# A change to a kernel

A Trainium2 kernel in raw Bass. Each change is traced through the code before it is run; then its result is given, and at the end why.

## The inputs

From the reference program:

~~~python
kernel_name = 'mk_recurrent_d2_jaxref_r4_91b905'
~~~

The reference program's inputs, by name, type and shape:

~~~text
L0_attn_x: float32 [4, 2048, 256]
L0_attn_w_qkv: float32 [768, 256]
L0_attn_w_out: float32 [256, 256]
L0_attn_b_out: float32 [256]
L0_ffn_gate_w: float32 [16, 256]
L0_ffn_We1: float32 [16, 127, 256]
L0_ffn_be1: float32 [16, 127]
L0_ffn_We3: float32 [16, 127, 256]
L0_ffn_be3: float32 [16, 127]
L0_ffn_We2: float32 [16, 255, 128]
L0_ffn_be2: float32 [16, 255]
L0_ffn_Ws1: float32 [255, 256]
L0_ffn_bs1: float32 [255]
L0_ffn_Ws3: float32 [255, 256]
L0_ffn_bs3: float32 [255]
L0_ffn_Ws2: float32 [255, 256]
L0_ffn_bs2: float32 [255]
L1_attn_W_q: float32 [256, 256]
L1_attn_W_k: float32 [256, 256]
L1_attn_W_v: float32 [256, 256]
L1_attn_W_o: float32 [256, 256]
L1_attn_gn_weight: float32 [256]
L1_attn_gn_bias: float32 [256]
L1_ffn_w_gate: float32 [704, 256]
L1_ffn_w_up: float32 [704, 256]
L1_ffn_w_down: float32 [256, 704]
~~~

## The kernel

This version passes the check below. Parts that the changes do not touch are left out, as marked.

~~~python
# ... lines 1 to 4 stand in the diff
ALU = mybir.AluOpType
ACT = mybir.ActivationFunctionType
AX = mybir.AxisListType.X
F32, F16, BF16, I32 = mybir.dt.float32, mybir.dt.float16, mybir.dt.bfloat16, mybir.dt.int32
P = 128
D = 256
C = D // P
BATCH, SEQ = 4, 2048
TOK = BATCH * SEQ
TILES = TOK // P
TB = SEQ // P
G = 4
GROUPS = TILES // G
H, DH = 16, 16
E, TOPK = 16, 2
INTER = 127
SINTER = 255
# ... lines 22 to 26 left out
FF = 704
FFC = -(-FF // P)
BLK = 16
SUB = 64
SUBS = P // SUB
RC = SUBS * C * SUB
CW = C * 2 * DH
Y_SCALE, ST_SCALE = 2.0 ** -4, 2.0 ** -8
WS = 64.0
EPS_LN, EPS_T, EPS_DEN, EPS_GN = 1e-5, 1e-6, 1e-6, 1e-5
LAG = 2
EXPERT_TILES = 2
# ... lines 39 to 42 left out
PACK = {}
# ... lines 44 to 48 left out
PACKQ = {"q": (0, D), "out": (D, D)}
# ... lines 50 to 52 left out
BIAS = {"e": (0, E * EB), "s13": (E * EB, 2 * SINTER), "s2": (E * EB + 2 * SINTER, OUTW),
# ... lines 54 to 57 left out
PACK1 = {}
_at = 0
for _name, _n in (("kv", 2 * D), ("q", D), ("out", D)):
    PACK1[_name] = (_at, _n)
    _at += _n
PACK1W = _at
GUW = C * 2 * 2 * FF
LATE = GUW + (2 * FF // P + FFC) * D
class Tile:
    def __init__(self, n, slot, pair, slot4=None):
        self.n, self.slot, self.pair, self.slot4 = n, slot, pair, slot4
def done4(t):
    return t.n + 5
def done(t):
    return t.n + (LAG + 1)
def prev(t):
    return t.n + LAG
def free(t):
    return t.n + 1
def landed(t):
    return 16 * t.pair + 16
def slot_free(t):
    return 16 * t.pair
def pipeline(eng, count, stages, slots=LAG, head=None):
# ... lines 82 to 84 left out
        for skew, stage in stages:
# ... lines 86 to 97 left out
        step(None, s)
def unrolled(count, stages, slots=LAG):
    depth = max(skew for skew, _ in stages)
    for s in range(count + depth):
# ... lines 102 to 107 stand in the diff
        self.nc, self.name, self.used = nc, name, []
        self.callback(self.clear)
    def clear(self):
        if self.used:
            self.nc.clear_and_free_semaphores(self.used)
            self.nc.all_engine_barrier()
    def sb(self, name, shape, dt=F32):
        return self.enter_context(self.nc.sbuf_tensor(f"{self.name}_{name}", shape, dt))
    def sem(self, name):
        self.used.append(self.nc.alloc_semaphore(name=f"{self.name}_{name}"))
        return self.used[-1]
    def sems(self, names):
        return [self.sem(n) for n in names.split()]
    def slot_sems(self, name):
        return [self.sem(f"{name}{u}") for u in range(LAG)]
def prime(eng, *sems):
    for s in sems:
        eng.sem_inc(s, LAG)
def through(eng, passed):
    eng.sem_inc(passed, 1)
# ... lines 128 to 133 left out
class SplitWeights:
    def __init__(self, ph, loads, jobs, stages=None):
        self.loads, self.jobs = loads, jobs
        self.stages = stages or [ph.sb(f"stage{n}", list(src.shape)) for n, (src, _, _) in enumerate(jobs)]
        self.landed_at = [ph.sem(f"stage{n}") for n in range(len(jobs))]
        self.const, self.hi, self.lo = ph.sems("wconst whi wlo")
    def sp_load(self, sp):
        for stage, ready, (src, _, _) in zip(self.stages, self.landed_at, self.jobs):
            sp.dma_start(stage[:], src).then_inc(ready, 16)
        for dst, src in self.loads:
            sp.dma_start(dst, src).then_inc(self.const, 16)
    def wait_constants(self, eng):
        eng.wait_ge(self.const, 16 * len(self.loads))
    def act_split(self, act):
        for stage, ready, (_, hi, _) in zip(self.stages, self.landed_at, self.jobs):
            act.wait_ge(ready, 16)
            act.activation(hi, stage[:], ACT.Copy, scale=WS).then_inc(self.hi, 1)
    def dve_split(self, dve):
        for n, (stage, (_, hi, lo)) in enumerate(zip(self.stages, self.jobs)):
            dve.wait_ge(self.hi, n + 1)
            dve.scalar_tensor_tensor(lo, stage[:], WS, hi, ALU.mult, ALU.subtract).then_inc(self.lo, 1)
    def wait_split(self, eng):
        eng.wait_ge(self.lo, len(self.jobs))
def as_float32(xT):
    return xT[:].rearrange("p t c m -> p t (c m)").bitcast(F32)
def token_groups(ap):
# ... lines 160 to 269 stand in the diff
    def __init__(self, ph, name, width, scale, work=None, rstep=None):
        self.width, self.blocks, self.scale_out = width, width // BLK, scale
        sb = lambda n, w, dt=F32: ph.sb(f"{name}_{n}", [P, LAG, w], dt)
        self.amax, self.step = sb("amax", self.blocks + 1), sb("step", self.blocks + 1)
        self.val = sb("val", width)
        self.big = sb("big", width, BF16)
        if rstep is None:
            own = sb("rstep", self.blocks)
            rstep = [own[:, u] for u in range(LAG)]
        self.rstep = rstep
        self.own_work = work is not None
        self.work = [self.val[:, u] if work is None else work[u % len(work)] for u in range(LAG)]
        self.work_free = prev if self.own_work and len(work) == 1 else free
        (self.am, self.st, self.rs, self.v, self.mg, self.up, self.q, self.xq, self.hi, self.lo, self.filled) = (
            ph.sem(f"{name}_{n}") for n in "amax step rstep v magic up q xq hi lo filled".split())
    def b3(self, a):
        return a.rearrange("p (b r) -> p b r", r=BLK)
    def wide(self, a):
        return a.unsqueeze(2).to_broadcast([P, self.blocks, BLK])
    def prime_act(self, act):
        prime(act, self.hi, self.mg)
    def prime_dve(self, dve):
        prime(dve, self.am, self.st, self.rs, self.v, self.up, self.q, self.xq)
        dve.memset(self.amax[:], 0.0).then_inc(self.filled, 1)
        dve.wait_ge(self.filled, 1)
    def prime_low(self, eng):
        prime(eng, self.lo)
    def dve_amax(self, dve, t, src):
        dve.tensor_reduce(self.amax[:, t.slot, 0:self.blocks], self.b3(src), AX, ALU.max,
                          apply_absolute_value=True).then_inc(self.am, 1)
    def dve_step(self, dve, t):
        u = t.slot
        dve.wait_ge(self.am, done(t))
        dve.tensor_scalar(self.step[:, u], self.amax[:, u], 1 / 6, 1e-12, ALU.mult, ALU.max).then_inc(self.st, 1)
    def dve_reciprocal(self, dve, t):
        u = t.slot
        dve.wait_ge(self.st, done(t))
        dve.reciprocal(self.rstep[u], self.step[:, u, 0:self.blocks]).then_inc(self.rs, 1)
# ... lines 308 to 316 left out
    def act_magic(self, act, t):
        u = t.slot
        act.wait_ge(self.v, done(t))
        act.wait_ge(self.q, free(t))
        act.activation(self.big[:, u], self.work[u], ACT.Abs, scale=self.MAGIC).then_inc(self.mg, 1)
    def dve_round(self, dve, t):
        u = t.slot
        dve.wait_ge(self.mg, done(t))
        dve.scalar_tensor_tensor(self.work[u], self.big[:, u], self.LEAST, self.work[u],
                                 ALU.max, ALU.subtract).then_inc(self.up, 1)
    def dve_grid(self, dve, t):
        u = t.slot
        dve.wait_ge(self.up, done(t))
        dve.scalar_tensor_tensor(self.work[u], self.big[:, u], self.LEAST, self.work[u],
                                 ALU.max, ALU.subtract).then_inc(self.q, 1)
    def dve_value(self, dve, t):
# ... lines 333 to 336 left out
        dve.tensor_tensor(self.b3(self.val[:, u]), self.b3(self.work[u]), self.wide(self.step[:, u, 0:self.blocks]),
                          ALU.mult).then_inc(self.xq, 1)
    def act_hi(self, act, t, out):
        act.wait_ge(self.xq, done(t))
        act.activation(out, self.shaped(t, out), ACT.Copy, scale=self.scale_out).then_inc(self.hi, 1)
    def low(self, eng, t, hi, lo):
        eng.wait_ge(self.hi, done(t))
        if self.scale_out == 1:
            eng.tensor_tensor(lo, self.shaped(t, hi), hi, ALU.subtract).then_inc(self.lo, 1)
        else:
            eng.scalar_tensor_tensor(lo, self.shaped(t, hi), self.scale_out, hi, ALU.mult, ALU.subtract).then_inc(self.lo, 1)
    def shaped(self, t, like):
        v = self.val[:, t.slot]
# ... lines 350 to 355 stand in the diff
    STEPS = GU_STEPS + DN_TILES
    WIN = 2
    def __init__(self, ph, ps, w_dram, ident, GU, DN):
        self.w_dram, self.ident = w_dram, ident
        self.win = ph.sb("win", [P, self.WIN, FF])
# ... lines 361 to 363 left out
        self.fq = Quant(ph, "fq", FF, WS)
        self.s_win = [ph.sem(f"win{n}") for n in range(self.STEPS)]
        self.s_turn, self.s_evac = ph.sems("wturn wevac")
        self.bank = ps[:, 7, :].bitcast(F16)
        self.groups = []
        for part in range(2):
# ... lines 370 to 374 left out
        both = 2 * FF // P
        for at, src, cs in ((0, self.dn_hi, range(0, 4)), (4, self.dn_hi, range(4, 8)), (8, self.dn_hi, range(8, both)),
                            (both, self.dn_lo, range(0, 3)), (both + 3, self.dn_lo, range(3, FFC))):
# ... lines 378 to 385 left out
    def sp_load(self, sp, n):
        if n >= self.WIN:
            sp.wait_ge(self.fq.v, LAG + n - self.WIN + 1)
        sp.dma_start(self.win[:, n % self.WIN], self.w_dram[:, n * FF:(n + 1) * FF]).then_inc(self.s_win[n], 16)
# ... lines 390 to 401 left out
    def dve_round(self, dve, n):
        t = self.tile(n)
        self.fq.dve_round(dve, t)
        self.fq.dve_grid(dve, t)
        self.fq.dve_value(dve, t)
    def dve_low(self, dve, n):
        self.fq.low(dve, self.tile(n), self.part16(n, 0), self.part16(n, 1))
    def act_magic(self, act, n):
        self.fq.act_magic(act, self.tile(n))
    def act_hi(self, act, n):
# ... lines 412 to 417 left out
    def pe_turn(self, pe, n):
        pe.wait_ge(self.fq.lo, LAG + (self.GU_STEPS if n < self.gu_groups else self.STEPS))
        if n:
            pe.wait_ge(self.s_evac, n)
        for k, tile in enumerate(self.groups[n][1]):
            ins = pe.transpose(self.bank[:, k * P:(k + 1) * P], tile, self.ident[:])
        ins.then_inc(self.s_turn, 1)
    def act_evacuate(self, act, n):
        dst, tiles = self.groups[n]
        act.wait_ge(self.s_turn, n + 1)
        src = self.bank[:, 0:len(tiles) * P]
# ... lines 429 to 472 stand in the diff
                            ins = split3(pe, bank, (x[:, c], x[:, C + c]), (GU[:, c, 0, cols], GU[:, c, 1, cols]),
                                         c == 0, c == C - 1)
# ... lines 475 to 543 stand in the diff
    EARLY = 3 * TILES // 4
    with Phase(nc, "front") as ph:
        weights = SplitWeights(ph, loads, jobs)
        xin = ph.sb("xin", [P, 4, G, D])
        stats = ph.sb("stats", [P, LAG, G, 6])
        mv = ph.sb("mv", [P, LAG, G, 2])
        ve, away, rstd, shift = (ph.sb(n, [P, LAG, G]) for n in ("ve", "away", "rstd", "shift"))
        xn = ph.sb("xn", [P, LAG, G, D])
        x16 = ph.sb("x16", [P, 4, G, 2 * D], F16)
# ... lines 553 to 559 left out
        m1, m2, a, b, w1, w2 = (ph.sb(n, [P, TILES]) for n in ("m1", "m2", "a", "b", "w1", "w2"))
# ... lines 561 to 567 left out
        s_xin, s_store = ([ph.sem(f"{n}{u}") for u in range(4)] for n in ("xin", "store"))
# ... lines 569 to 577 left out
        block = ph.enter_context(nc.Block())
        x_groups = token_groups(x_dram)
        half = lambda t, h: xT_all[:, t.n * G + 2 * h:t.n * G + 2 * h + 2].rearrange("p k c m -> p (k c m)")
# ... lines 581 to 584 left out
            def load(t):
                if t.n >= 4:
                    sp.wait_ge(s_xn, t.n - 3)
                sp.dma_start(xin[:, t.n % 4], x_groups[t.n]).then_inc(s_xin[t.n % 4], 16)
# ... lines 589 to 626 left out
            def part_lo(t):
                pool.wait_ge(s_hi, t.n + 1)
                pool.tensor_tensor(x16[:, t.n % 4, :, D:2 * D], xn[:, t.slot], x16[:, t.n % 4, :, 0:D],
                                   ALU.subtract).then_inc(s_lo, 1)
# ... lines 631 to 672 left out
            def weights_hi(t):
                if t.n == 1:
                    weights.act_split(act)
# ... lines 676 to 721 left out
            def statistics(t):
                dve.wait_ge(s_xin[t.n % 4], 16 * (t.n // 4) + 16)
                for k in range(G):
                    ins = dve.bn_stats(stats[:, t.slot, k], xin[:, t.n % 4, k])
                ins.then_inc(s_stats, 1)
# ... lines 727 to 839 left out
        th = ph.sb("th", [P, LAG, SINTER])
        u1 = ph.sb("u1", [P, LAG, SINTER])
        rows = late[:, LAG * 2 * D * 2 + 4 * 2 * D:LAG * 2 * D * 2 + 4 * 2 * D + 4 * 2 * D * 2].bitcast(F32).rearrange(
            "p (u k d) -> p u k d", u=4, k=2)
# ... lines 844 to 846 left out
        hT = ph.sb("hT", [P, 4, 2 * C, P], F16)
        x16 = late[:, LAG * 2 * D * 2:LAG * 2 * D * 2 + 4 * 2 * D].rearrange("p (u k) -> p u k", u=4)
# ... lines 849 to 855 left out
        s_hT, s_x16, s_scat = ([ph.sem(f"{n}{u}") for u in range(4)] for n in ("hT", "x16", "scat"))
# ... lines 857 to 866 left out
        block = ph.enter_context(nc.Block())
# ... lines 868 to 873 left out
            def turn(t):
                sp.wait_ge(s_hlo, done(t))
                if t.n >= 4:
                    sp.wait_ge(s_z, t.n - 4 + LAG + 1)
                sp.dma_start_transpose(hT[:, t.n % 4], hs16[:, t.n % 4].rearrange("p k d -> p (k d)")
                                       ).then_inc(s_hT[t.n % 4], 16)
# ... lines 880 to 1050 left out
    up, width, U = 2 * INTER, INTER + 1, EXPERT_TILES
# ... lines 1052 to 1055 left out
        th, u1 = ph.sb("th", [P, LAG, U, INTER]), ph.sb("u1", [P, LAG, U, INTER])
        rows = late[:, 0:4 * 2 * U * D * 2].bitcast(F32).rearrange("p (u j k d) -> p u j k d", u=4, j=2, k=U)
# ... lines 1058 to 1060 left out
        hT = ph.sb("hT", [P, 4, 2, U, P], F16)
# ... lines 1062 to 1068 left out
        s_store, s_hT = ([ph.sem(f"{n}{u}") for u in range(4)] for n in ("store", "hT"))
        hp = [ps[:, 2 + u, 0:U * up].rearrange("p (k n) -> p k n", k=U) for u in range(LAG)]
        op = [ps[:, 5 + u, 0:U * OUTW].rearrange("p (k n) -> p k n", k=U) for u in range(LAG)]
        block = ph.enter_context(nc.Block())
# ... lines 1073 to 1223 left out
def phase_attend_combine(nc, ps, xT_all, wq, B_out, ones2, ident, kvm16, x_dram, w_fp4, GU, DN, z_dram, rows_dram,
                         w_lo, w_hi, pos_lo, pos_hi, x1_dram):
    U, ROWS, SECOND, OUTS = 2, 6, 2, 3
# ... lines 1227 to 1229 left out
        q16 = ph.sb("q16", [P, LAG, 2, C, N], F16)
# ... lines 1231 to 1240 left out
        ops = [ps[:, 4 + u, :].rearrange("p (k d) -> p k d", k=U) for u in range(OUTS)]
        y, ob = ph.sb("y", [P, ROWS, G, D]), ph.sb("ob", [P, SECOND, G, D])
        xin, zin = ph.sb("xin", [P, LAG, G, D]), ph.sb("zin", [P, LAG, G, D])
# ... lines 1244 to 1254 left out
        weights = WeightRounding(ph, ps, w_fp4, ident, GU, DN)
# ... lines 1256 to 1263 left out
        block = ph.enter_context(nc.Block())
# ... lines 1265 to 1287 left out
            def turn(t):
                sp.wait_ge(s_ohi, done(t))
                sp.wait_ge(s_olo, done(t))
                sp.wait_ge(s_out, free(t))
                sp.dma_start_transpose(oT[:, t.slot].rearrange("p k c m -> p (k c) m"),
                                       o16[:, t.slot].rearrange("p k a d -> p (k a d)")).then_inc(s_oT[t.slot], 16)
# ... lines 1294 to 1580 left out
def phase_retention(nc, ps, xT_all, w1, tables, ident, ystat, yT_all, late):
    parity, causal, kdecay, qdecay, sdecay, keep_state = tables
    DIAG, U = 2 * D + DH, 3
    with Phase(nc, "ret") as ph:
# ... lines 1585 to 1592 left out
        q16 = ph.sb("q16", [P, U, 2, C, P], F16)
# ... lines 1594 to 1606 left out
        turned = ps[:, 7, D:2 * D].bitcast(F16)
        block = ph.enter_context(nc.Block())
# ... lines 1609 to 1833 left out
        def _(pool):
# ... lines 1835 to 1849 left out
            def states_lo(t):
                u = t.slot4
                pool.wait_ge(s_sthi, after(t))
                pool.tensor_tensor(st16[:, u, 1], state[:, u], st16[:, u, 0], ALU.subtract).then_inc(s_stlo, 1)
            pipeline(pool, TILES, [(4, states_lo), (2, keys_lo), (3, queries_lo), (4, scores_lo)], 3)
def phase_output(nc, ps, ystat, gn, blocks32, mhalf, yT_all, w1, x1_dram, g1_all, out_dram, late):
    BC, ROWS, TURNED = BATCH * C, 6, 3
    with Phase(nc, "out") as ph:
        agg = ph.sb("agg", [P, BC, 2])
        m, d, e, ve, rstd = (ph.sb(n, [P, BC]) for n in "m d e ve rstd".split())
# ... lines 1860 to 1866 stand in the diff
        ops = [ps[:, 2 * u:2 * u + 2, :].rearrange("p b (k d) -> p (b k) d", d=D) for u in range(TURNED)]
        block = ph.enter_context(nc.Block())
        @block.sync
        def _(sp):
            def load(t):
                if t.n >= ROWS:
                    sp.wait_ge(s_store[t.n % ROWS], 16 * (t.n // ROWS))
                sp.dma_start(x1[:, t.n % ROWS], token_groups(x1_dram)[t.n]).then_inc(s_in[t.n % ROWS], 16)
            def store(t):
                sp.wait_ge(s_sum, t.n + 1)
                sp.dma_start(token_groups(out_dram)[t.n], x1[:, t.n % ROWS]).then_inc(s_store[t.n % ROWS], 16)
# ... lines 1878 to 1881 left out
        def _(pe):
# ... lines 1883 to 1886 left out
            def project(t):
# ... lines 1888 to 1899 left out
        def _(dve):
# ... lines 1901 to 1916 left out
            dve.tensor_scalar(ve[:], ps[:, 7, 0:BC], EPS_GN, None, ALU.add).then_inc(s_ve, 1)
            dve.wait_ge(s_rstd, 1)
            a, off = affine[:, 0], affine[:, 1]
            wide = lambda k: gn[:, k].unsqueeze(1).to_broadcast([P, BATCH, C])
            flat = lambda v: v.rearrange("p (b c) -> p b c", c=C)
            step(dve.tensor_tensor(flat(a), flat(rstd[:]), wide(0), ALU.mult))
            step(dve.tensor_tensor(d[:], ps[:, 6, 0:BC], a, ALU.mult))
            dve.tensor_tensor(flat(off), wide(1), flat(d[:]), ALU.subtract).then_inc(s_affine, 1)
# ... lines 1925 to 1935 stand in the diff
            act.wait_ge(s_affine, 1)
            def normalise(t):
                u, b = t.n % TURNED, t.n // (TB // G)
                if t.n >= TURNED:
                    act.wait_ge(s_lo, t.n - TURNED + 1)
                    act.wait_ge(s_o, t.n - TURNED + 1)
                for c in range(C):
                    ins = act.activation(yn[:, u, c], yT_all[:, t.n * G:(t.n + 1) * G, c], ACT.Identity,
                                         scale=affine[:, 0, b * C + c:b * C + c + 1], bias=affine[:, 1, b * C + c:b * C + c + 1])
# ... lines 1945 to 1949 left out
        def _(pool):
            pool.wait_ge(s_ve, 1)
            pool.tensor_tensor(rstd[:], ve[:], mhalf[:, 0:BC], ALU.pow).then_inc(s_rstd, 1)
            def part_lo(t):
# ... lines 1954 to 1959 left out
def program(nc, a):
    scratch = lambda n, shape, dt=F32: nc.dram_tensor(n, shape, dt, kind="Internal").ap()
    x16_dram = scratch("x16_dram", [TOK, 2 * D], F16)
    slots_dram = scratch("slots_dram", [SLOT_TILES * P, 2 * D], F16)
    z_dram, x1_dram = (scratch(n, [TOK, D]) for n in ("z_dram", "x1_dram"))
    rows_dram = scratch("rows_dram", [SLOT_TILES * P, D])
    b_dram = scratch("b_dram", [2, 1, BIASW], F16)
    with Phase(nc, "all") as keep:
        ps = keep.enter_context(nc.psum_tensor("ps", [P, 8, 512], F32))
        ident = keep.sb("ident", [P, P], F16)
        ones2 = keep.sb("ones2", [P, P], F16)
        mhalf = keep.sb("mhalf", [P, 2 * G])
        xT_all = keep.sb("xT_all", [P, TILES, 2 * C, P], F16)
        blocks2 = keep.sb("blocks2", [P, C * P])
        blocks = blocks2[:, 0:P]
        mhalf8 = keep.sb("mhalf8", [P, BATCH * C])
        late = keep.sb("late", [P, LATE], F16)
        GU = late[:, 0:GUW].rearrange("p (c k n) -> p c k n", c=C, k=2)
        DN = late[:, GUW:LATE].rearrange("p (c d) -> p c d", d=D)
        with Phase(nc, "moe0") as keep0:
# ... lines 1980 to 1984 left out
            with Phase(nc, "l0") as l0:
# ... lines 1986 to 1991 left out
                with Phase(nc, "l0moe") as l0moe:
# ... lines 1993 to 2020 left out
                    with Phase(nc, "moe") as moe:
# ... lines 2022 to 2024 left out
                        phase_experts(nc, ps, E16, B16, ones2, mhalf[:, G:2 * G].rearrange("p (k u) -> p k u", k=2),
                                      tile_expert, slots_dram, rows_dram, late, kv_sum, kvm16, blocks, heads)
                phase_attend_combine(nc, ps, xT_all, wq, B_out, ones2, ident, kvm16, a["x"], a["w_fp4"], GU, DN, z_dram,
                                     rows_dram, w_lo, w_hi, pos_lo, pos_hi, x1_dram)
        layer1(nc, a, ps, ident, mhalf, mhalf8, blocks2, xT_all, x1_dram, GU, DN, late)
# ... lines 2030 to 2057 stand in the diff
    chunks = lambda w: w.reshape(-1, P, w.shape[1])
    wqkv = np.asarray(i["L0_attn_w_qkv"])
    out = {"x": np.asarray(i["L0_attn_x"]).reshape(TOK, D)}
    out["w_pack0"] = chunks(np.concatenate([
        T("L0_ffn_gate_w"), wqkv[D:3 * D].T, T("L0_ffn_Ws1"), T("L0_ffn_Ws3"), T("L0_ffn_Ws2")], axis=1))
# ... lines 2063 to 2079 left out
    out["c_parity"] = np.tile(p // DH % 2 == np.arange(2), (1, 1)).astype(f)
    causal = (dist[None, :] >= dist[:, None]) * (ST_SCALE * np.ones((SUB, SUB)))
    out["c_causal"] = np.tile(causal, (2, RC // SUB)).astype(f)
    out["c_kdecay"] = np.tile((np.repeat(gamma, DH)[None] ** -dist[:, None].astype(float)) / WS, (2, 1)).astype(f)
    per_row = np.repeat(gamma, DH).reshape(C, P).T
    qd = per_row[:, :, None] ** dist * (Y_SCALE / ST_SCALE / np.sqrt(DH) / WS)
    out["c_qdecay"] = np.tile(qd, (1, 1, SUBS)).astype(f)
# ... lines 2087 to 2089 left out
    out["c_keep"] = np.tile(1.0 - ending, (P, 1)).astype(f)
# ... lines 2091 to 2116 left out
~~~

## The check

Each version is built for the chip and then run in the instruction-level simulator with its race detector on. The run must end, and the outputs must be finite and agree with the reference within bounds. A version can fail by a data race, a semaphore race, a deadlock, NaN or inf, wrong values, a read of memory that it has not written, or a refusal by the build. The simulator fills memory that was never written with NaN and refuses most reads of bytes that still belong to an earlier tile. The race detector takes semaphore waits and drains, with what follows from them, as order. Queue order serves between TensorE's matmuls and transposes, except in the row-tile case below; on another engine it does not order a compute instruction's write after an earlier compute instruction's read, whatever the distance. It also counts as data races, when nothing orders them, two engines on one PSUM bank and 32-partition quadrant, reads included; two matmuls from different row tiles of one tiling mode into one bank and quadrant; and two Pool instructions in which different Q7 cores both read or both write the same 16 partitions, the cores being counted from each operand's start partition. A wait on an engine's compute instruction covers its earlier compute instructions. Most reads of SBUF or PSUM bytes last written under another tensor's name are refused, padding included.

## Change 1, to the kernel above

~~~diff
--- before.py
+++ after.py
@@ -1,4 +1,5 @@
 from contextlib import ExitStack
+import math
 import numpy as np
 import concourse.bass as bass
 from concourse import mybir
@@ -102,6 +103,13 @@
         for skew, stage in stages:
             if 0 <= s - skew < count:
                 stage(Tile(s - skew, (s - skew) % LAG, (s - skew) // LAG, (s - skew) % slots))
+def pair_of(t):
+    return Tile(t.n // 2, t.slot4 // 2, t.n // 4)
+def even(stage):
+    def run(t):
+        if t.slot4 % 2 == 0:
+            stage(pair_of(t))
+    return run
 class Phase(ExitStack):
     def __init__(self, nc, name):
         super().__init__()
@@ -160,110 +168,6 @@
     return ap.rearrange("(g k p) d -> g p k d", k=G, p=P)
 def token_tiles(ap):
     return ap.rearrange("(t p) d -> t p d", p=P)
-def phase_norm_fp4(nc, ps, x_dram, mhalf, xT_all, xq_T):
-    with Phase(nc, "normB") as ph:
-        xin = ph.sb("xin", [P, 4, G, D])
-        stats = ph.sb("stats", [P, LAG, G, 6])
-        mv = ph.sb("mv", [P, LAG, G, 2])
-        ve, away, rstd, shift = (ph.sb(n, [P, LAG, G]) for n in ("ve", "away", "rstd", "shift"))
-        xn = ph.sb("xn", [P, LAG, G, D])
-        x16 = ph.sb("x16", [P, LAG, G, 2 * D], F16)
-        q16 = ph.sb("q16", [P, LAG, G, 2 * D], F16)
-        fq = Quant(ph, "fq", G * D, 1.0,
-                   work=[ps[:, 2 * u:2 * u + 2, :].rearrange("p b k -> p (b k)") for u in range(LAG)],
-                   rstep=[ps[:, 4, u * 64:(u + 1) * 64] for u in range(LAG)])
-        s_turn, s_qturn = (ph.slot_sems(n) for n in ("turn", "qturn"))
-        s_xin = [ph.sem(f"xin{n}") for n in range(4)]
-        s_stats, s_mv, s_ve, s_rstd, s_shift, s_xn, s_hi, s_lo, s_pass = ph.sems(
-            "stats mv ve rstd shift xn hi lo pass")
-        block = ph.enter_context(nc.Block())
-        x_groups = token_groups(x_dram)
-        rows = lambda t: xn[:, t.slot].rearrange("p k d -> p (k d)")
-        @block.sync
-        def _(sp):
-            def load(t):
-                if t.n >= 4:
-                    sp.wait_ge(s_xn, t.n - 4 + LAG + 1)
-                sp.dma_start(xin[:, t.n % 4], x_groups[t.n]).then_inc(s_xin[t.n % 4], 16)
-            def turned(dst, src, t):
-                return (dst[:, t.n * G:(t.n + 1) * G].rearrange("p k c m -> p (k c) m"),
-                        src[:, t.slot].rearrange("p k d -> p (k d)"))
-            def turn(t):
-                sp.wait_ge(s_lo, done(t))
-                sp.dma_start_transpose(*turned(xT_all, x16, t)).then_inc(s_turn[t.slot], 16)
-            def turn_q(t):
-                sp.wait_ge(fq.lo, done(t))
-                sp.dma_start_transpose(*turned(xq_T, q16, t)).then_inc(s_qturn[t.slot], 16)
-            unrolled(GROUPS, [(0, load), (3, turn), (5, turn_q)])
-            for u in range(LAG):
-                sp.wait_ge(s_turn[u], 16 * (GROUPS // LAG))
-                sp.wait_ge(s_qturn[u], 16 * (GROUPS // LAG))
-        @block.gpsimd
-        def _(pool):
-            prime(pool, s_rstd, s_shift, s_lo)
-            fq.prime_low(pool)
-            def rsqrt(t):
-                pool.wait_ge(s_ve, done(t))
-                pool.wait_ge(s_xn, free(t))
-                pool.tensor_tensor(rstd[:, t.slot], ve[:, t.slot], mhalf[:, 0:G], ALU.pow).then_inc(s_rstd, 1)
-                pool.wait_ge(s_rstd, done(t))
-                pool.tensor_tensor(shift[:, t.slot], away[:, t.slot], rstd[:, t.slot], ALU.mult).then_inc(s_shift, 1)
-            def part_lo(t):
-                pool.wait_ge(s_hi, done(t))
-                pool.tensor_tensor(x16[:, t.slot, :, D:2 * D], xn[:, t.slot], x16[:, t.slot, :, 0:D],
-                                   ALU.subtract).then_inc(s_lo, 1)
-            pipeline(pool, GROUPS, [(0, rsqrt), (3, lambda t: fq.low(pool, t, q16[:, t.slot, :, 0:D], q16[:, t.slot, :, D:2 * D])),
-                                    (1, part_lo)])
-        @block.vector
-        def _(dve):
-            prime(dve, s_stats, s_mv, s_ve)
-            fq.prime_dve(dve)
-            def statistics(t):
-                dve.wait_ge(s_xin[t.slot4], 16 * (t.n // 4) + 16)
-                for k in range(G):
-                    ins = dve.bn_stats(stats[:, t.slot, k], xin[:, t.slot4, k])
-                ins.then_inc(s_stats, 1)
-            def variance(t):
-                dve.wait_ge(s_stats, done(t))
-                through(dve, s_pass)
-                for k in range(G):
-                    ins = dve.bn_aggr(mv[:, t.slot, k], stats[:, t.slot, k])
-                ins.then_inc(s_mv, 1)
-                dve.wait_ge(s_mv, done(t))
-                dve.wait_ge(s_shift, free(t))
-                dve.tensor_scalar(away[:, t.slot], mv[:, t.slot, :, 0], -1.0, None, ALU.mult)
-                dve.tensor_scalar(ve[:, t.slot], mv[:, t.slot, :, 1], EPS_LN, None, ALU.add).then_inc(s_ve, 1)
-            def maxima(t):
-                dve.wait_ge(s_xn, done(t))
-                fq.dve_amax(dve, t, rows(t))
-            pipeline(dve, GROUPS, [(0, statistics),
-                                   (1, maxima),
-                                   (0, variance),
-                                   (2, lambda t: fq.dve_round(dve, t)),
-                                   (1, lambda t: fq.dve_step(dve, t)),
-                                   (2, lambda t: fq.dve_grid(dve, t)),
-                                   (1, lambda t: fq.dve_reciprocal(dve, t)),
-                                   (2, lambda t: fq.dve_value(dve, t)),
-                                   (1, lambda t: fq.dve_scale(dve, t, rows(t)))], 4)
-        @block.scalar
-        def _(act):
-            prime(act, s_xn, s_hi)
-            fq.prime_act(act)
-            def normalise(t):
-                act.wait_ge(s_shift, done(t))
-                act.wait_ge(s_lo, free(t))
-                act.wait_ge(fq.v, free(t))
-                for k in range(G):
-                    ins = act.activation(xn[:, t.slot, k], xin[:, t.slot4, k], ACT.Identity,
-                                         scale=rstd[:, t.slot, k:k + 1], bias=shift[:, t.slot, k:k + 1])
-                ins.then_inc(s_xn, 1)
-                act.wait_ge(s_xn, done(t))
-                act.wait_ge(s_turn[t.slot], slot_free(t))
-                act.activation(x16[:, t.slot, :, 0:D], xn[:, t.slot], ACT.Copy).then_inc(s_hi, 1)
-            def quantised_hi(t):
-                act.wait_ge(s_qturn[t.slot], slot_free(t))
-                fq.act_hi(act, t, q16[:, t.slot, :, 0:D])
-            pipeline(act, GROUPS, [(0, normalise), (2, quantised_hi), (1, lambda t: fq.act_magic(act, t))], 4)
 class Quant:
     MAGIC = 2.0 ** 22
     LEAST = 1.5 * 2.0 ** 22
@@ -350,6 +254,34 @@
         if len(like.shape) == 3:
             v = v.rearrange("p (k d) -> p k d", d=like.shape[2])
         return v
+class QuantApart(Quant):
+    def dve_step(self, dve, t):
+        u = t.slot
+        dve.wait_ge(self.am, done(t))
+        dve.wait_ge(self.xq, free(t))
+        dve.tensor_scalar(self.step[:, u], self.amax[:, u], 1 / 6, 1e-12, ALU.mult, ALU.max).then_inc(self.st, 1)
+    def dve_scale(self, dve, t, src):
+        u = t.slot
+        dve.wait_ge(self.rs, done(t))
+        dve.wait_ge(self.q, self.work_free(t))
+        dve.scalar_tensor_tensor(self.b3(self.work[u]), self.b3(src), 1 - 2.0 ** -22,
+                                 self.wide(self.rstep[u]), ALU.mult, ALU.mult).then_inc(self.v, 1)
+    def act_magic(self, act, t):
+        u = t.slot
+        act.wait_ge(self.v, done(t))
+        act.wait_ge(self.xq, free(t))
+        act.activation(self.big[:, u], self.work[u], ACT.Abs, scale=self.MAGIC).then_inc(self.mg, 1)
+    def dve_grid(self, dve, t):
+        u = t.slot
+        dve.wait_ge(self.up, done(t))
+        dve.scalar_tensor_tensor(self.big[:, u], self.big[:, u], self.LEAST, self.work[u],
+                                 ALU.max, ALU.subtract).then_inc(self.q, 1)
+    def pool_value(self, pool, t):
+        u = t.slot
+        pool.wait_ge(self.q, done(t))
+        pool.wait_ge(self.hi, free(t))
+        pool.tensor_tensor(self.b3(self.val[:, u]), self.b3(self.big[:, u]), self.wide(self.step[:, u, 0:self.blocks]),
+                           ALU.mult).then_inc(self.xq, 1)
 class WeightRounding:
     GU_TILES, DN_TILES = 2 * FF // P, D // P
     GU_STEPS = GU_TILES * D // FF
@@ -429,44 +361,83 @@
         if n >= self.gu_groups:
             src = src.rearrange("p (c m) -> p c m", m=D)
         act.activation(dst, src, ACT.Copy).then_inc(self.s_evac, 1)
-def phase_ffn(nc, ps, xq_T, GU, DN, loads, jobs):
-    half, both = FF // 2, 2 * FF // P
+def phase_norm_ffn(nc, ps, x_dram, mhalf, xT_all, xq_T, GU, DN, W1, apart, loads, jobs):
+    half, both, K, U = FF // 2, 2 * FF // P, 11, 2
+    PAIRS = TILES // U
     with Phase(nc, "ffn") as ph:
+        rows = W1[:].rearrange("p c k n -> p (c k n)").bitcast(F32).rearrange("p (a u k d) -> p a u k d", a=2, u=LAG, k=U)
+        xin, xn = rows[:, 0], rows[:, 1]
+        rows16 = apart[:].rearrange("p (a u k d) -> p a u k d", a=2, u=LAG, k=U)
+        x16, q16 = rows16[:, 0], rows16[:, 1]
+        flat = lambda v: v.rearrange("p k d -> p (k d)")
+        stats = ph.sb("stats", [P, LAG, U, 6])
+        mv = ph.sb("mv", [P, LAG, U, 2])
+        ve, away, rstd, shift = (ph.sb(n, [P, LAG, U]) for n in ("ve", "away", "rstd", "shift"))
         th = ph.sb("th", [P, LAG, 2, half])
+        up0 = ph.sb("up0", [P, LAG, half])
         h = ph.sb("h", [P, LAG, FF])
-        h16 = ph.sb("h16", [P, 4, 2 * FF], F16)
-        hT = ph.sb("hT", [P, 4, both, P], F16)
+        h16 = ph.sb("h16", [P, LAG, 2 * FF], F16)
+        hT = ph.sb("hT", [P, LAG, both, P], F16)
         gate = [ps[:, 2 * k, 0:half] for k in range(2)]
         upp = [ps[:, 2 * k + 1, 0:half] for k in range(2)]
         spare = ps[:, 4:6, :].rearrange("p b k -> p (b k)")
-        fq = Quant(ph, "fq", FF, 1.0, work=[spare[:, 0:FF]],
-                   rstep=[spare[:, FF + u * 64:FF + u * 64 + FF // BLK] for u in range(LAG)])
-        later = hT[:, 1:4].rearrange("p u c m -> p (u c m)").bitcast(F32)
-        weights = SplitWeights(ph, loads, jobs, [later[:, n * PACK1W:(n + 1) * PACK1W] for n in range(len(jobs))])
+        down_ps = ps[:, 6, 0:D]
+        at = [FF + u * 64 for u in range(2 * LAG)]
+        fq = QuantApart(ph, "fq", FF, 1.0, work=[spare[:, 0:FF]],
+                        rstep=[spare[:, at[u]:at[u] + FF // BLK] for u in range(LAG)])
+        nq = Quant(ph, "nq", U * D, 1.0, work=[ps[:, 7, :]],
+                   rstep=[spare[:, at[LAG + u]:at[LAG + u] + U * D // BLK] for u in range(LAG)])
+        stage = nq.val[:].rearrange("p u k -> p (u k)")
+        s_xin, s_turn, s_qturn, s_hT = (ph.slot_sems(n) for n in ("xin", "turn", "qturn", "hT"))
+        s_stats, s_mv, s_ve, s_rstd, s_shift, s_xn, s_hi, s_lo, s_pass = ph.sems(
+            "stats mv ve rstd shift xn hi lo pass")
         s_up, s_th, s_h = ([ph.sem(f"{n}{k}") for k in range(2)] for n in ("up", "th", "h"))
-        s_down, s_g, s_pass = ph.sems("down g pass")
-        s_hT = [ph.sem(f"hT{n}") for n in range(4)]
-        down_ps = [ps[:, 6 + u, 0:D] for u in range(LAG)]
+        s_upc, s_down, s_g, s_const, s_whi, s_wlo = ph.sems("upc down g const whi wlo")
+        s_stage = [ph.sem(f"stage{n}") for n in range(len(jobs))]
         block = ph.enter_context(nc.Block())
+        x_pairs = x_dram.rearrange("(n k p) d -> n p k d", k=U, p=P)
         @block.sync
         def _(sp):
-            def turn(t):
+            def load(p):
+                if p.n >= LAG:
+                    sp.wait_ge(s_xn, p.n - LAG + LAG + 1)
+                sp.dma_start(xin[:, p.slot], x_pairs[p.n]).then_inc(s_xin[p.slot], 16)
+            def turn_x(p):
+                sp.wait_ge(s_lo, done(p))
+                sp.dma_start_transpose(xT_all[:, U * p.n:U * p.n + U].rearrange("p k c m -> p (k c) m"),
+                                       flat(x16[:, p.slot])).then_inc(s_turn[p.slot], 16)
+            def turn_q(p):
+                sp.wait_ge(nq.lo, done(p))
+                sp.dma_start_transpose(xq_T[:, U * p.n:U * p.n + U].rearrange("p k c m -> p (k c) m"),
+                                       flat(q16[:, p.slot])).then_inc(s_qturn[p.slot], 16)
+                if p.n == PAIRS - 1:
+                    for u in range(LAG):
+                        sp.wait_ge(s_turn[u], 16 * (PAIRS // LAG))
+                        sp.wait_ge(s_qturn[u], 16 * (PAIRS // LAG))
+                    for dst, src in loads:
+                        sp.dma_start(dst, src).then_inc(s_const, 16)
+                    sp.dma_start(stage, jobs[0][0]).then_inc(s_stage[0], 16)
+            def turn_h(t):
                 sp.wait_ge(fq.lo, done(t))
-                through(sp, s_pass)
-                sp.wait_ge(s_down, t.n + 1)
-                through(sp, s_pass)
-                sp.dma_start_transpose(hT[:, t.slot4], h16[:, t.slot4]).then_inc(s_hT[t.slot4], 16)
-            weights.sp_load(sp)
-            pipeline(sp, TILES, [(0, turn)], 4)
-            weights.wait_constants(sp)
+                sp.wait_ge(s_down, free(t))
+                sp.dma_start_transpose(hT[:, t.slot], h16[:, t.slot]).then_inc(s_hT[t.slot], 16)
+            unrolled(TILES, [(0, even(load)), (6, even(turn_x)), (9, even(turn_q)), (K + 6, turn_h)], 4)
+            sp.wait_ge(s_wlo, 1)
+            sp.dma_start(stage, jobs[1][0]).then_inc(s_stage[1], 16)
+            sp.wait_ge(s_const, 16 * len(loads))
         @block.tensor
         def _(pe):
-            prime(pe, *s_up)
-            pe.sem_inc(s_down, 4)
+            prime(pe, *s_up, s_down)
             def project(k):
                 def stage(t):
                     x = xq_T[:, bass.ds(t.n, 1)].rearrange("p o c m -> p (o c) m")
-                    pe.wait_ge(s_h[k], prev(t))
+                    if k == 0:
+                        if t.slot4 % 2 == 0:
+                            pe.wait_ge(s_qturn[t.slot4 // 2], landed(pair_of(t)))
+                        pe.wait_ge(s_th[0], prev(t))
+                        pe.wait_ge(s_upc, prev(t))
+                    else:
+                        pe.wait_ge(s_h[1], prev(t))
                     for n, bank in ((0, gate[k]), (1, upp[k])):
                         cols = slice(n * FF + k * half, n * FF + (k + 1) * half)
                         for c in range(C):
@@ -475,69 +446,141 @@
                     ins.then_inc(s_up[k], 1)
                 return stage
             def down(t):
-                pe.wait_ge(s_hT[t.slot4], 16 * (t.n // 4) + 16)
-                pe.wait_ge(s_g, free(t))
+                pe.wait_ge(s_hT[t.slot], landed(t))
+                pe.wait_ge(s_g, prev(t))
                 for c in range(both + FFC):
-                    ins = pe.matmul(down_ps[t.slot], hT[:, t.slot4, c % both], DN[:, c], start=c == 0,
+                    ins = pe.matmul(down_ps, hT[:, t.slot, c % both], DN[:, c], start=c == 0,
                                     stop=c == both + FFC - 1, skip_group_check=True)
                 ins.then_inc(s_down, 1)
-            pipeline(pe, TILES, [(5, down), (0, project(0)), (0, project(1))], 4)
+            pipeline(pe, TILES, [(7, down), (0, project(0)), (0, project(1))], 4)
         @block.scalar
         def _(act):
+            prime(act, s_xn, s_hi, *s_th, s_upc, s_g)
             fq.prime_act(act)
-            prime(act, *s_th, s_g)
-            weights.act_split(act)
+            nq.prime_act(act)
+            def normalise(p):
+                act.wait_ge(s_shift, done(p))
+                act.wait_ge(s_lo, free(p))
+                act.wait_ge(nq.v, free(p))
+                for k in range(U):
+                    ins = act.activation(xn[:, p.slot, k], xin[:, p.slot, k], ACT.Identity,
+                                         scale=rstd[:, p.slot, k:k + 1], bias=shift[:, p.slot, k:k + 1])
+                ins.then_inc(s_xn, 1)
+            def upper(p):
+                act.wait_ge(s_xn, done(p))
+                act.wait_ge(s_turn[p.slot], slot_free(p))
+                act.activation(x16[:, p.slot, :, 0:D], xn[:, p.slot], ACT.Copy).then_inc(s_hi, 1)
+            def quantised_hi(p):
+                act.wait_ge(s_qturn[p.slot], slot_free(p))
+                nq.act_hi(act, p, q16[:, p.slot, :, 0:D])
             def sigmoid(k):
                 def stage(t):
                     act.wait_ge(s_up[k], done(t))
                     act.wait_ge(s_h[k], free(t))
                     act.activation(th[:, t.slot, k], gate[k], ACT.Silu, scale=1 / WS).then_inc(s_th[k], 1)
                 return stage
+            def up_copy(t):
+                act.wait_ge(s_up[0], done(t))
+                act.activation(up0[:, t.slot], upp[0], ACT.Copy, scale=1 / WS).then_inc(s_upc, 1)
             def hidden_hi(t):
-                act.wait_ge(s_hT[t.slot4], 16 * (t.n // 4))
-                fq.act_hi(act, t, h16[:, t.slot4, 0:FF])
+                act.wait_ge(s_hT[t.slot], slot_free(t))
+                fq.act_hi(act, t, h16[:, t.slot, 0:FF])
             def output(t):
-                act.wait_ge(s_down, done4(t))
+                act.wait_ge(s_down, done(t))
                 out = as_float32(xq_T)[:, bass.ds(t.n, 1)].rearrange("p o d -> p (o d)")
-                act.activation(out, down_ps[t.slot], ACT.Silu, scale=1 / WS).then_inc(s_g, 1)
-            pipeline(act, TILES, [(0, sigmoid(0)),
-                                  (6, output),
-                                  (0, sigmoid(1)),
-                                  (2, hidden_hi),
-                                  (1, lambda t: fq.act_magic(act, t))], 4)
+                act.activation(out, down_ps, ACT.Silu, scale=1 / WS).then_inc(s_g, 1)
+            def weights_hi(t):
+                for n, job in enumerate(jobs):
+                    if isinstance(t.n, int) and t.n == TILES - 6 + 5 * n:
+                        act.wait_ge(s_stage[n], 16)
+                        act.activation(job[1], stage, ACT.Copy, scale=WS).then_inc(s_whi, 1)
+            pipeline(act, TILES, [(K, sigmoid(0)), (K, up_copy), (6, even(lambda p: nq.act_magic(act, p))),
+                                  (K + 5, hidden_hi), (K, sigmoid(1)), (K + 8, output), (3, even(normalise)),
+                                  (4, even(upper)), (7, even(quantised_hi)), (K + 8, weights_hi),
+                                  (K + 2, lambda t: fq.act_magic(act, t))], 4)
         @block.vector
         def _(dve):
+            prime(dve, s_stats, s_mv, s_ve, s_h[1])
             fq.prime_dve(dve)
-            prime(dve, *s_h)
-            def swish(k):
-                def stage(t):
-                    u = t.slot
-                    dve.wait_ge(s_th[k], done(t))
-                    dve.wait_ge(fq.v, free(t))
-                    dve.scalar_tensor_tensor(h[:, u, k * half:(k + 1) * half], th[:, u, k], 1 / WS, upp[k],
-                                             ALU.mult, ALU.mult).then_inc(s_h[k], 1)
-                return stage
+            nq.prime_dve(dve)
+            def statistics(t):
+                u, k = t.slot4 // 2, t.slot4 % 2
+                dve.wait_ge(s_xin[u], landed(Tile(t.n // 2, u, t.n // 4)))
+                dve.bn_stats(stats[:, u, k], xin[:, u, k]).then_inc(s_stats, 1)
+            def variance(p):
+                dve.wait_ge(s_stats, U * p.n + U + LAG)
+                through(dve, s_pass)
+                for k in range(U):
+                    ins = dve.bn_aggr(mv[:, p.slot, k], stats[:, p.slot, k])
+                ins.then_inc(s_mv, 1)
+                dve.wait_ge(s_mv, done(p))
+                dve.wait_ge(s_shift, free(p))
+                dve.tensor_scalar(away[:, p.slot], mv[:, p.slot, :, 0], -1.0, None, ALU.mult)
+                dve.tensor_scalar(ve[:, p.slot], mv[:, p.slot, :, 1], EPS_LN, None, ALU.add).then_inc(s_ve, 1)
+            def maxima_norm(p):
+                dve.wait_ge(s_xn, done(p))
+                nq.dve_amax(dve, p, flat(xn[:, p.slot]))
+            def swish(t):
+                u = t.slot
+                dve.wait_ge(s_th[1], done(t))
+                dve.wait_ge(fq.v, free(t))
+                dve.scalar_tensor_tensor(h[:, u, half:FF], th[:, u, 1], 1 / WS, upp[1],
+                                         ALU.mult, ALU.mult).then_inc(s_h[1], 1)
             def maxima(t):
                 for ready in s_h:
                     dve.wait_ge(ready, done(t))
                 fq.dve_amax(dve, t, h[:, t.slot])
             def weights_lo(t):
-                if isinstance(t.n, int) and t.n == 0:
-                    weights.dve_split(dve)
-            pipeline(dve, TILES, [(1, swish(0)),
-                                  (1, swish(1)),
-                                  (2, weights_lo),
-                                  (1, maxima),
-                                  (2, lambda t: fq.dve_round(dve, t)),
-                                  (1, lambda t: fq.dve_step(dve, t)),
-                                  (2, lambda t: fq.dve_grid(dve, t)),
-                                  (1, lambda t: fq.dve_reciprocal(dve, t)),
-                                  (2, lambda t: fq.dve_value(dve, t)),
-                                  (1, lambda t: fq.dve_scale(dve, t, h[:, t.slot]))])
+                for n, job in enumerate(jobs):
+                    if isinstance(t.n, int) and t.n == TILES - 6 + 5 * n:
+                        dve.wait_ge(s_whi, n + 1)
+                        dve.scalar_tensor_tensor(job[2], stage, WS, job[1], ALU.mult, ALU.subtract).then_inc(s_wlo, 1)
+            pipeline(dve, TILES, [(0, statistics),
+                                  (K + 1, swish),
+                                  (K + 2, maxima),
+                                  (1, even(variance)),
+                                  (K + 3, lambda t: fq.dve_round(dve, t)),
+                                  (K + 2, lambda t: fq.dve_step(dve, t)),
+                                  (5, even(maxima_norm)),
+                                  (6, even(lambda p: nq.dve_round(dve, p))),
+                                  (K + 3, lambda t: fq.dve_grid(dve, t)),
+                                  (K + 2, lambda t: fq.dve_reciprocal(dve, t)),
+                                  (5, even(lambda p: nq.dve_step(dve, p))),
+                                  (6, even(lambda p: nq.dve_grid(dve, p))),
+                                  (K + 2, lambda t: fq.dve_scale(dve, t, h[:, t.slot])),
+                                  (5, even(lambda p: nq.dve_reciprocal(dve, p))),
+                                  (6, even(lambda p: nq.dve_value(dve, p))),
+                                  (5, even(lambda p: nq.dve_scale(dve, p, flat(xn[:, p.slot])))),
+                                  (K + 8, weights_lo)], 4)
         @block.gpsimd
         def _(pool):
+            prime(pool, s_rstd, s_shift, s_lo, s_h[0])
             fq.prime_low(pool)
-            pipeline(pool, TILES, [(0, lambda t: fq.low(pool, t, h16[:, t.slot4, 0:FF], h16[:, t.slot4, FF:2 * FF]))], 4)
+            nq.prime_low(pool)
+            def rsqrt(p):
+                pool.wait_ge(s_ve, done(p))
+                pool.wait_ge(s_xn, free(p))
+                pool.tensor_tensor(rstd[:, p.slot], ve[:, p.slot], mhalf[:, 0:U], ALU.pow).then_inc(s_rstd, 1)
+                pool.wait_ge(s_rstd, done(p))
+                pool.tensor_tensor(shift[:, p.slot], away[:, p.slot], rstd[:, p.slot], ALU.mult).then_inc(s_shift, 1)
+            def part_lo(p):
+                pool.wait_ge(s_hi, done(p))
+                pool.tensor_tensor(x16[:, p.slot, :, D:2 * D], xn[:, p.slot], x16[:, p.slot, :, 0:D],
+                                   ALU.subtract).then_inc(s_lo, 1)
+            def quantised_lo(p):
+                nq.low(pool, p, q16[:, p.slot, :, 0:D], q16[:, p.slot, :, D:2 * D])
+            def swish(t):
+                u = t.slot
+                pool.wait_ge(s_upc, done(t))
+                pool.wait_ge(s_th[0], done(t))
+                pool.wait_ge(fq.v, free(t))
+                pool.tensor_tensor(h[:, u, 0:half], th[:, u, 0], up0[:, u], ALU.mult).then_inc(s_h[0], 1)
+            pipeline(pool, TILES, [(K + 1, swish),
+                                   (2, even(rsqrt)),
+                                   (K + 4, lambda t: fq.pool_value(pool, t)),
+                                   (5, even(part_lo)),
+                                   (8, even(quantised_lo)),
+                                   (K + 5, lambda t: fq.low(pool, t, h16[:, t.slot, 0:FF], h16[:, t.slot, FF:2 * FF]))], 4)
 def phase_front(nc, ps, x_dram, ident, mhalf, mhalf8, xT_all, x16_dram, gate, scores, loads, jobs, consts, w_lo, w_hi,
                 pos_lo, pos_hi, tile_expert, slots_dram, zeros, spare, b16, b_dram, B16, B_out, s_zeroed):
     fewer, rev, tile_start, padding, ones, spread = consts
@@ -1860,7 +1903,7 @@
         affine = ph.sb("affine", [P, 2, BC])
         y16 = ph.sb("y16", [P, TURNED, 2, C, G, P], F16)
         yn = late[:, 0:TURNED * C * G * P * 2].bitcast(F32).rearrange("p (u c k m) -> p u c k m", u=TURNED, c=C, k=G)
-        x1, prod = ph.sb("x1", [P, ROWS, G, D]), ph.sb("prod", [P, LAG, G, D])
+        x1, prod = ph.sb("x1", [P, ROWS, G, D]), ph.sb("prod", [P, G, D])
         s_step, s_mean, s_e, s_var, s_ve, s_rstd, s_affine = ph.sems("step mean e var ve rstd affine")
         s_yn, s_hi, s_lo, s_o, s_prod, s_sum = ph.sems("yn hi lo o prod sum")
         s_in, s_store = ([ph.sem(f"{n}{u}") for u in range(ROWS)] for n in ("in", "store"))
@@ -1925,11 +1968,11 @@
             def add(t):
                 u = t.n % ROWS
                 dve.wait_ge(s_o, t.n + 1)
-                dve.scalar_tensor_tensor(prod[:, t.slot], ops[t.n % TURNED], 1 / WS, g1_all[:, t.n * G:(t.n + 1) * G], ALU.mult,
+                dve.scalar_tensor_tensor(prod[:], ops[t.n % TURNED], 1 / WS, g1_all[:, t.n * G:(t.n + 1) * G], ALU.mult,
                                          ALU.mult).then_inc(s_prod, 1)
                 dve.wait_ge(s_prod, t.n + 1)
                 dve.wait_ge(s_in[u], 16 * (t.n // ROWS) + 16)
-                dve.tensor_tensor(x1[:, u], prod[:, t.slot], x1[:, u], ALU.add).then_inc(s_sum, 1)
+                dve.tensor_tensor(x1[:, u], prod[:], x1[:, u], ALU.add).then_inc(s_sum, 1)
             unrolled(GROUPS, [(0, add)])
         @block.scalar
         def _(act):
@@ -2030,28 +2073,30 @@
 def layer1(nc, a, ps, ident, mhalf, mhalf8, blocks2, xT_all, x1_dram, GU, DN, late):
     with Phase(nc, "l1") as l1:
         xq_T = l1.sb("xq_T", [P, TILES, 2 * C, P], F16)
-        phase_norm_fp4(nc, ps, x1_dram, mhalf, xT_all, xq_T)
-        with Phase(nc, "l1b") as l1:
-            yT_all = as_float32(xT_all).rearrange("p t (c m) -> p t c m", c=C)
-            W1 = l1.sb("W1", [P, C, 2, PACK1W], F16)
-            ystat = l1.sb("ystat", [P, C, TILES, 6])
-            gn = l1.sb("gn", [P, 2, C])
-            def w1(name, c, part, lo=0, n=None):
-                at, width = PACK1[name]
-                return W1[:, c, part, at + lo:at + lo + (width if n is None else n)]
-            with Phase(nc, "tables") as tb:
-                parity = tb.sb("parity", [P, 2])
-                causal = tb.sb("causal", [P, RC])
-                kdecay, qdecay = tb.sb("kdecay", [P, D]), tb.sb("qdecay", [P, C, P])
-                sdecay = tb.sb("sdecay", [P, CW])
-                keep_state = tb.sb("keep_state", [P, TILES])
-                tables = ((parity, "c_parity"), (causal, "c_causal"), (kdecay, "c_kdecay"), (qdecay, "c_qdecay"),
-                          (sdecay, "c_sdecay"), (keep_state, "c_keep"), (gn, "gn"))
-                phase_ffn(nc, ps, xq_T, GU, DN, [(dst[:], a[name]) for dst, name in tables],
-                          [(a["w_pack1"][c], W1[:, c, 0], W1[:, c, 1]) for c in range(C)])
-                phase_retention(nc, ps, xT_all, w1, (parity, causal, kdecay, qdecay, sdecay, keep_state), ident,
-                                ystat, yT_all, late)
-            phase_output(nc, ps, ystat, gn, blocks2[:, 0:P], mhalf8, yT_all, w1, x1_dram, as_float32(xq_T), a["out"], late)
+        yT_all = as_float32(xT_all).rearrange("p t (c m) -> p t c m", c=C)
+        W1 = l1.sb("W1", [P, C, 2, PACK1W], F16)
+        apart = l1.sb("apart", [P, 8 * 2 * D], F16)
+        at = [0]
+        def place(shape):
+            n, lo = math.prod(shape), at[0]
+            at[0] += n
+            v = apart[:, 2 * lo:2 * lo + 2 * n].bitcast(F32)
+            names = "abc"[:len(shape)]
+            return v if len(shape) == 1 else v.rearrange(f"p ({' '.join(names)}) -> p {' '.join(names)}",
+                                                         **dict(zip(names[1:], shape[1:])))
+        ystat, gn = place([C, TILES, 6]), place([2, C])
+        parity, causal, kdecay, qdecay = place([2]), place([RC]), place([D]), place([C, P])
+        sdecay, keep_state = place([CW]), place([TILES])
+        def w1(name, c, part, lo=0, n=None):
+            at, width = PACK1[name]
+            return W1[:, c, part, at + lo:at + lo + (width if n is None else n)]
+        tables = ((parity, "c_parity"), (causal, "c_causal"), (kdecay, "c_kdecay"), (qdecay, "c_qdecay"),
+                  (sdecay, "c_sdecay"), (keep_state, "c_keep"), (gn, "gn"))
+        phase_norm_ffn(nc, ps, x1_dram, mhalf, xT_all, xq_T, GU, DN, W1, apart, [(dst, a[name]) for dst, name in tables],
+                       [(a["w_pack1"][c], W1[:, c, 0], W1[:, c, 1]) for c in range(C)])
+        phase_retention(nc, ps, xT_all, w1, (parity, causal, kdecay, qdecay, sdecay, keep_state), ident,
+                        ystat, yT_all, late)
+        phase_output(nc, ps, ystat, gn, blocks2[:, 0:P], mhalf8, yT_all, w1, x1_dram, as_float32(xq_T), a["out"], late)
 def host_layout(i):
     c = np.ascontiguousarray
     T = lambda n: np.asarray(i[n]).T
~~~

### Trace

1. Hunks, in order.
 - `import math`, used by `place`.
 - `pair_of` and `even` turn tile stages into pair stages.
 - `phase_norm_fp4` is removed with its semaphores.
 - `QuantApart` is new: the rounding result goes to `big`, and Pool forms `val`.
 - `phase_ffn` becomes `phase_norm_ffn`. Rows of x sit in `W1` and 16-bit rows in `apart`. PSUM: banks 0-3 for gate/up, 4-5 `spare`, 6 `down_ps`, 7 norm work. `s_upc`, `s_const`, `s_whi`, `s_wlo` and `s_stage` are new, and skews are based on K=11.
 - `prod` loses its slots in `phase_output`.
 - `layer1` places the tables in `apart`.

2. Shapes. `W1` holds 2·2·1024 = 4096 F16, or 2048 F32. `rows` needs 2·2·2·256 = 2048. `apart` holds 4096 F16 and `rows16` gives d=512. `place` uses 768+4+2+256+256+256+64+64 = 1670 of 2048 F32. `stage` is 2·512 = 1024 = PACK1W. All fit, and each view keeps its parent's name.

3. `pair_of`: tile 6 has slot4 2, so pair 3, slot 1, round 1. Pair 3 mod 2 = 1 and 3//2 = 1, so the mapping is right. `load` for pair 2 waits `s_xn` at 3, which is the prime of 2 plus normalise(0). Statistics for pair 0 run at DVE steps 0 and 1. `variance` waits U·0+2+2 = 4 at step 1, after statistics(1) in the list.

4. Are the aliases freed in time? Tables and stage 0 are loaded after both `s_turn` and both `s_qturn` counts reach 16·16. Those counts follow all `part_lo`, `nq.low` and normalise work, so `apart`, `nq.val`, `xin` and `xn` are idle. ACT's write to `W1[:, 0, 0]` waits `s_stage[0]`, and DVE's waits `s_whi`. Job 1's load waits `s_wlo` at 1, after DVE read the stage, and DVE itself waited on ACT. This closes.

5. Norm rows. Normalise(p) waits `s_lo` and `nq.v` for p-2. Through `s_hi` this covers `upper`'s read too. `upper` waits `s_turn` for the old `x16`, and `quantised_hi` waits `s_qturn`. These orders hold.

6. `QuantApart` operands. Pool reads `big`, `step`, `th` and `up0`, all in SBUF, and writes SBUF, so it never touches PSUM. `up0[slot]` is rewritten after sigmoid(0)'s wait on `s_h[0]` at free(t), which is Pool's swish(t-2). `big` is rewritten after `xq` at free(t), Pool's value(t-2). Both close.

7. PSUM banks 4 and 5. `spare` is 1024 F32, and the fq work is `spare[:, 0:FF]`, columns 0-703: all of bank 4 and the first 192 columns of bank 5. `at` = 704, 768, 832, 896. The fq steps take 704 and 768, and the nq steps 832-863 and 896-927, all in bank 5. Does ACT read bank 5 while DVE uses the nq steps?

8. DVE step 13. The tail of the list is fq.scale(0), then nq.reciprocal of tile 8 (pair 4, skew 5), then nq.scale of pair 4. fq.scale(0) raises `fq.v` to 3. `act_magic(0)` waits `fq.v` at 3 and reads `self.work[0]`, columns 0-703, bank 5 included. Meanwhile `nq.dve_reciprocal` writes `spare[:, 832:864]`, bank 5, on the same 128 partitions, waiting only on `nq.st`. Its successor reads that bank, waiting on `nq.rs` and `nq.xq`. None of these implies `fq.mg` at 3.

9. Could another wait order them? DVE first waits for `fq.mg` of tile 0 in `dve_round`, at step 14 (K+3). ACT's magic waits on scale(0), which precedes the reciprocal, and never on `nq.rs`. Neither direction is ordered. The columns are disjoint, but the Trainium skill's page on PSUM says two engines in one bank and quadrant collide even at disjoint columns. The old phase had only the fq reciprocal there, issued after the `dve_round` that waited on `mg`. The new nq stages sit between scale and that wait. The pattern repeats at each odd step from 13 while pairs remain.

10. Bank 7. nq.scale is the last DVE use before ACT's nq magic, and nq.round waits `nq.mg` before touching it again. Bank 6 goes between PE and ACT by `s_down` and `s_g`. Banks 0-3: project(0) waits `s_th[0]` and `s_upc`, and project(1) waits `s_h[1]`. No collision is found there.

11. Progress through `s_g`. PE lists `(7, down), (0, project(0))`, so down(1) precedes project0(8). down(1) waits `s_g` at prev = 3: the prime of 2 plus output(0). ACT lists sigmoid(0) at 11 first and output at 19, so at ACT step 19 sigmoid0(8) precedes output(0). sigmoid0(8) waits `s_up[0]` at 11, which needs project0(8). If the partly omitted `pipeline` keeps list order, as `unrolled` does in print, this is a closed cycle: down(1) → output(0) → sigmoid0(8) → project0(8) → down(1).

12. Which comes first? The bank conflict is in DVE and ACT step 13 with pair 4 and tile 0. To reach it PE needs only projections of the first tiles, before any down(1). The cycle stops the kernel at ACT step 19. down(0) needs `s_g` at 2, already primed, so nothing stalls earlier.

13. `phase_output`: `prod` is written by add(t+1) after sum(t) read it. Between them DVE waits only `s_o`; the wait for its own work, on `s_prod`, stands before the sum. `s_o` comes from PE, and with three `ops` slots nothing printed ties it to sum(t). That is a possible write-after-read race on DVE, but in a later phase.

14. Forecast: the unordered use of PSUM bank 5 by ACT's fq magic and DVE's nq reciprocal is met first, whatever the timing. The `s_g` cycle ranks second and would appear as a hang if it were reported instead. The `prod` reuse is third.

Verdict before the run: it fails with a data race (chance of passing: 4 in 100).

### Result

The version failed with a data race.

~~~text
PsumBankConflict: PSUM bank conflict (core 0): Activation READ(ps) and the earlier DVE WRITE(ps) both use PSUM bank 5, partitions 0-31, and nothing orders them: the earlier instruction is DVE instruction #2081 and engine Activation is only synchronized with DVE instructions through #2080.
Prior Instruction I-21436 : DVE Reciprocal wait:S[ffn_nq_step]>=7 out=[dt.float32@ps_set+2880:[[4096, 128], [1, 32]]] in=[dt.float32@ffn_nq_step_set:[[66, 128], [1, 32]]]  update:S[ffn_nq_rstep]++1
Current Instruction I-20574 : ACT Activation wait:S[ffn_fq_xq]>=1 out=[dt.bfloat16@ffn_fq_big_set:[[1408, 128], [1, 704]]] in=[dt.float32@ps_set+2048:[[4096, 128], [1, 704]], 0, 4194304, 0] func=ActivationFunctionType.Abs  update:S[ffn_fq_magic]++1
~~~

## Trying a fix

Step 8 found it. DVE #2081 is pair 4's reciprocal (`ffn_nq_step` >= 7); column 2880 - 2048 = 832 lies in bank 5, which ACT's magic(0) reads. `fq.dve_scale` must come after the nq stages, costing no space. Steps 11 and 13 name two further faults, also mended.

~~~diff
--- before.py
+++ after.py
@@ -280,5 +280,5 @@
         u = t.slot
         pool.wait_ge(self.q, done(t))
-        pool.wait_ge(self.hi, free(t))
+        pool.wait_ge(self.lo, free(t))
         pool.tensor_tensor(self.b3(self.val[:, u]), self.b3(self.big[:, u]), self.wide(self.step[:, u, 0:self.blocks]),
                            ALU.mult).then_inc(self.xq, 1)
@@ -453,5 +453,5 @@
                                     stop=c == both + FFC - 1, skip_group_check=True)
                 ins.then_inc(s_down, 1)
-            pipeline(pe, TILES, [(7, down), (0, project(0)), (0, project(1))], 4)
+            pipeline(pe, TILES, [(0, project(0)), (0, project(1)), (7, down)], 4)
         @block.scalar
         def _(act):
@@ -548,8 +548,8 @@
                                   (5, even(lambda p: nq.dve_step(dve, p))),
                                   (6, even(lambda p: nq.dve_grid(dve, p))),
-                                  (K + 2, lambda t: fq.dve_scale(dve, t, h[:, t.slot])),
                                   (5, even(lambda p: nq.dve_reciprocal(dve, p))),
                                   (6, even(lambda p: nq.dve_value(dve, p))),
                                   (5, even(lambda p: nq.dve_scale(dve, p, flat(xn[:, p.slot])))),
+                                  (K + 2, lambda t: fq.dve_scale(dve, t, h[:, t.slot])),
                                   (K + 8, weights_lo)], 4)
         @block.gpsimd
@@ -1969,4 +1969,6 @@
                 u = t.n % ROWS
                 dve.wait_ge(s_o, t.n + 1)
+                if t.n:
+                    dve.wait_ge(s_sum, t.n)
                 dve.scalar_tensor_tensor(prod[:], ops[t.n % TURNED], 1 / WS, g1_all[:, t.n * G:(t.n + 1) * G], ALU.mult,
                                          ALU.mult).then_inc(s_prod, 1)
~~~

`fq.v` now follows every nq access of bank 5, and the next one follows `dve_round`'s wait on `fq.mg`. `down` after both projections opens the `s_g` cycle. `pool_value` waits for `fq.lo` of tile t-2, whose Pool read of `val` was unordered before its rewrite, and `prod` waits for `s_sum`. No space is added. The risk is a hidden fault in left-out lines, such as base `dve_scale` or the space total. Chance of passing: 66 in 100.

The patched version passed the check.

The run confirms that the four edits together pass; none was tried alone, and nothing was run on a chip. The moved `fq.dve_scale` cures the bank conflict. It gives up the overlap of ACT's magic with nq reciprocal, value and scale of the same step. `down` now queues behind both projections. The edits for the `s_g` cycle, `fq.val` and `prod` are not proven needed. The forecast's risk in base `dve_scale` was a guess at left-out lines.

## Why change 1 failed

The check's rule decides the case: two engines on one PSUM bank and 32-partition quadrant must be ordered, whatever the columns. Before the change the norm ran in a phase of its own. In the FFN phase DVE's next use of the shared banks after fq scale came behind `dve_round`'s wait on `mg`, so the handover by `fq.v` and `fq.mg` was enough.

A chip would be harmed whenever the two overlap: the Trainium skill's page on PSUM measures `PSUM_COLLISION`, with wrong data for colliding reads, even on disjoint columns.

The trace in hindsight. The first forecast was right, by the right cause; steps 7 to 9 decided it and hold.

Step 11's cycle was never run by itself. It rests on the partly left-out `pipeline` keeping list order. In the patched version project0(8) and project1(8) precede down(1), so the cycle is open.

Step 13's `prod` race was not run alone either and leans on partly unprinted code. The added `dve.wait_ge(s_sum, t.n)` orders the sum's read before the rewrite.

The trace missed one more hazard. Step 6 checks `big` and `up0` but not `fq.val`, which Pool's `fq.low(t-2)` reads and Pool's `pool_value(t)` rewrites. The printed waits there were `q` at `done(t)` and `hi` at `free(t)`; neither covers that read, and Pool's queue order does not order a write after an earlier read. The patched version waits for `lo` in place of `hi`, which covers both, since `low` itself waits for `hi`.

Step 8's account of nq scale's waits uses an unprinted `Quant.dve_scale`, but the finding needs only the printed reciprocal.

To carry over. When two pipelines are merged and their PSUM scratch shares a bank, check each access listed between one engine's handover increment and its next wait that covers the other engine's access, by bank and quadrant rather than by column.
